# Slot schedule for the first FFN products that the tensor engine begins inside the attention loop

A Trainium2 kernel in raw Bass, reviewed for correctness before it was run.

## The reference

~~~python
import numpy as np
import jax
import jax.numpy as jnp
def _softmax(x, axis=-1):
    return jax.nn.softmax(x, axis=axis)
def _gelu(x):
    return jax.nn.gelu(x, approximate=True)
def _silu(x):
    return jax.nn.silu(x)
def _sigmoid(x):
    return jax.nn.sigmoid(x)
def _layernorm(x, axis=-1, eps=1e-05):
    m = jnp.mean(x, axis=axis, keepdims=True)
    v = jnp.var(x, axis=axis, keepdims=True)
    return (x - m) / jnp.sqrt(v + eps)
def _scatter_add(tgt, idx, src, axis=0):
    return tgt.at[idx].add(src)
def _segment_sum(src, seg, n):
    return jax.ops.segment_sum(src, seg, n)
kernel_name = 'mk_macaron_d1_jaxref_r8_2dfe1f'
def setup_inputs(seed: int=0):
    np.random.seed(seed)
    _w = jnp.asarray
    def _L0_attn_setup():
        import jax, jax.numpy as jnp
        import numpy as np
        HEADS = 16
        DIM_HEAD = 64
        SEG = 64
        THETA = 10000.0
        NEG_INF = -1e+30
        def _rotate_half(t):
            t2 = t.reshape(*t.shape[:-1], t.shape[-1] // 2, 2)
            return jnp.stack((-t2[..., 1], t2[..., 0]), axis=-1).reshape(t.shape)
        key = jax.random.key(seed)
        ks = jax.random.split(key, 4)
        b, n, d = (2, 512, 128)
        dim_inner = HEADS * DIM_HEAD
        seq = jax.random.normal(ks[0], (b, n, d), dtype=jnp.float32)
        g_norm = jnp.ones((d,), dtype=jnp.float32)
        W_qkv = jax.random.normal(ks[1], (d, 3 * dim_inner), dtype=jnp.float32) * d ** (-0.5)
        W_out = jax.random.normal(ks[2], (dim_inner, d), dtype=jnp.float32) * dim_inner ** (-0.5)
        pm = jax.random.normal(ks[3], (2, HEADS, 16, DIM_HEAD), dtype=jnp.float32) * 0.02
        return {'seq': seq, 'g_norm': g_norm, 'W_qkv': W_qkv, 'W_out': W_out, 'pm': pm}
    _L0_attn_in = _L0_attn_setup()
    def _L0_ffn_setup():
        import jax, jax.numpy as jnp
        import numpy as np
        D_MODEL = 128
        N_EXPERTS = 8
        TOP_K = 2
        HIDDEN = 4 * D_MODEL
        key = jax.random.key(seed)
        ks = jax.random.split(key, 6)
        B, S = (2, 256)
        x = jax.random.normal(ks[0], (B, S, D_MODEL), dtype=jnp.float32)
        shared_w1 = jax.random.normal(ks[1], (HIDDEN, D_MODEL), dtype=jnp.float32) * 0.02
        shared_w2 = jax.random.normal(ks[2], (D_MODEL, HIDDEN), dtype=jnp.float32) * 0.02
        experts_w1 = jax.random.normal(ks[3], (N_EXPERTS, HIDDEN, D_MODEL), dtype=jnp.float32) * 0.02
        experts_w2 = jax.random.normal(ks[4], (N_EXPERTS, D_MODEL, HIDDEN), dtype=jnp.float32) * 0.02
        gate_w = jax.random.normal(ks[5], (N_EXPERTS, D_MODEL), dtype=jnp.float32) * 0.02
        return {'x': x, 'shared_w1': shared_w1, 'shared_w2': shared_w2, 'experts_w1': experts_w1, 'experts_w2': experts_w2, 'gate_w': gate_w}
    _L0_ffn_in = _L0_ffn_setup()
    _d = {'L0_attn_seq': _L0_attn_in['seq'], 'L0_attn_g_norm': _L0_attn_in['g_norm'], 'L0_attn_W_qkv': _L0_attn_in['W_qkv'], 'L0_attn_W_out': _L0_attn_in['W_out'], 'L0_attn_pm': _L0_attn_in['pm'], 'L0_ffn_shared_w1': _L0_ffn_in['shared_w1'], 'L0_ffn_shared_w2': _L0_ffn_in['shared_w2'], 'L0_ffn_experts_w1': _L0_ffn_in['experts_w1'], 'L0_ffn_experts_w2': _L0_ffn_in['experts_w2'], 'L0_ffn_gate_w': _L0_ffn_in['gate_w']}
    _x0 = _d['L0_attn_seq']
    _d['L0_attn_seq'] = jax.random.normal(jax.random.fold_in(jax.random.key(seed), 1), (8, 256, 128), dtype=_x0.dtype)
    del _x0
    return _d
def reference(L0_attn_seq, L0_attn_g_norm, L0_attn_W_qkv, L0_attn_W_out, L0_attn_pm, L0_ffn_shared_w1, L0_ffn_shared_w2, L0_ffn_experts_w1, L0_ffn_experts_w2, L0_ffn_gate_w):
    def _L0_attn_ref(seq, g_norm, W_qkv, W_out, pm):
        import jax, jax.numpy as jnp
        import numpy as np
        HEADS = 16
        DIM_HEAD = 64
        SEG = 64
        THETA = 10000.0
        NEG_INF = -1e+30
        def _rotate_half(t):
            t2 = t.reshape(*t.shape[:-1], t.shape[-1] // 2, 2)
            return jnp.stack((-t2[..., 1], t2[..., 0]), axis=-1).reshape(t.shape)
        b, n_tot, dim = seq.shape
        p = pm.shape[2]
        dh = DIM_HEAD
        eps = jnp.asarray(jnp.finfo(seq.dtype).eps, seq.dtype)
        x = seq * jax.lax.rsqrt(jnp.mean(seq * seq, axis=-1, keepdims=True) + eps) * g_norm
        qkv = x @ W_qkv
        q, k, v = jnp.split(qkv, 3, axis=-1)
        def split_heads(t):
            return t.reshape(b, n_tot, HEADS, dh).transpose(0, 2, 1, 3)
        q, k, v = map(split_heads, (q, k, v))
        pos = jnp.arange(n_tot, dtype=seq.dtype)
        inv_freq = 1.0 / THETA ** (jnp.arange(0, dh, 2, dtype=seq.dtype) / dh)
        ang = jnp.repeat(pos[:, None] * inv_freq, 2, axis=-1)
        cos, sin = (jnp.cos(ang), jnp.sin(ang))
        q = q * cos + _rotate_half(q) * sin
        k = k * cos + _rotate_half(k) * sin
        w = n_tot // SEG
        def seg_fold(t):
            return t.reshape(b, HEADS, w, SEG, dh).transpose(0, 2, 1, 3, 4).reshape(b * w, HEADS, SEG, dh)
        q, k, v = map(seg_fold, (q, k, v))
        pmk = jnp.broadcast_to(pm[0], (b * w, HEADS, p, dh))
        pmv = jnp.broadcast_to(pm[1], (b * w, HEADS, p, dh))
        k = jnp.concatenate((pmk, k), axis=-2)
        v = jnp.concatenate((pmv, v), axis=-2)
        scores = jnp.einsum('bhid,bhjd->bhij', q, k) * dh ** (-0.5)
        i = jnp.arange(SEG)[:, None]
        j = jnp.arange(SEG + p)[None, :]
        mask = (j < p) | (j - p <= i)
        scores = jnp.where(mask, scores, NEG_INF)
        attn = jax.nn.softmax(scores, axis=-1)
        out = jnp.einsum('bhij,bhjd->bhid', attn, v)
        out = out.transpose(0, 2, 1, 3).reshape(b * w, SEG, HEADS * dh)
        out = out @ W_out
        return out.reshape(b, n_tot, dim)
    def _L0_ffn_ref(x, shared_w1, shared_w2, experts_w1, experts_w2, gate_w):
        import jax, jax.numpy as jnp
        import numpy as np
        D_MODEL = 128
        N_EXPERTS = 8
        TOP_K = 2
        HIDDEN = 4 * D_MODEL
        B, S, D = x.shape
        T = B * S
        x_flat = x.reshape(T, D)
        shared = jnp.einsum('td,dh->th', x_flat, shared_w1.T)
        shared = jnp.einsum('th,hd->td', jax.nn.silu(shared), shared_w2.T)
        gate_logits = x_flat @ gate_w.T
        top_k_gates, top_k_idx = jax.lax.top_k(gate_logits, TOP_K)
        top_k_gates = jax.nn.softmax(top_k_gates, axis=1)
        gates = jnp.zeros((T, N_EXPERTS), dtype=x.dtype)
        gates = gates.at[jnp.arange(T)[:, None], top_k_idx].set(top_k_gates)
        h = jnp.einsum('td,ehd->teh', x_flat, experts_w1)
        expert_out = jnp.einsum('teh,edh->ted', jax.nn.silu(h), experts_w2)
        selected = jnp.einsum('ted,te->td', expert_out, gates)
        return (shared + selected).reshape(B, S, D)
    x = L0_attn_seq
    x = x + 0.5 * _L0_ffn_ref(_layernorm(x, axis=-1), L0_ffn_shared_w1, L0_ffn_shared_w2, L0_ffn_experts_w1, L0_ffn_experts_w2, L0_ffn_gate_w)
    x = x + _L0_attn_ref(_layernorm(x, axis=-1), L0_attn_g_norm, L0_attn_W_qkv, L0_attn_W_out, L0_attn_pm)
    x = x + 0.5 * _L0_ffn_ref(_layernorm(x, axis=-1), L0_ffn_shared_w1, L0_ffn_shared_w2, L0_ffn_experts_w1, L0_ffn_experts_w2, L0_ffn_gate_w)
    return x
_drawn_inputs = setup_inputs
def setup_inputs(seed=0):
    import zlib
    import numpy as np
    out = dict(_drawn_inputs(seed))
    spreads = {'L0_attn_g_norm': (1.0, 0.2)}
    factors = {'L0_attn_pm': 31.897}
    for name, (base, spread) in spreads.items():
        noise = np.random.default_rng([zlib.crc32(name.encode()), seed]).standard_normal(out[name].shape)
        drawn = base * np.exp(spread * noise) if base else spread * noise
        out[name] = jnp.asarray(drawn.astype(out[name].dtype))
    for name, factor in factors.items():
        out[name] = (out[name] * factor).astype(out[name].dtype)
    return out
~~~

## The kernel before

This version passed the check below.

Parts that the change does not touch are left out, as marked.

~~~python
from contextlib import ExitStack
import concourse.bass as bass
from concourse import mybir
F32 = mybir.dt.float32
F32R = mybir.dt.float32r
BF16 = mybir.dt.bfloat16
ALU = mybir.AluOpType
ACT = mybir.ActivationFunctionType
AX_X = mybir.AxisListType.X
P = 128
N = 512
NT = N // P
HEADS, DH, SEG, PM = 16, 64, 64, 16
HP = HEADS // 2
PAIRS = HP * NT
KEYS = P + PM
OWN = (0, P + 2 * PM)
PERSISTENT = slice(P, P + 2 * PM)
EXPERTS = 8
FE = 1 + EXPERTS
FJ = 4
FC = FE * FJ
LN_EPS = 1e-5
RMS_EPS = 2.0 ** -23
MASKED = -1e30
QK_COLS = 3 * DH
Q_AT = 2 * FE
K_AT = Q_AT + HP * QK_COLS // N
V_AT = K_AT + HP * QK_COLS // N
OUT_AT = V_AT + 2
BLOCKS = OUT_AT + 2
STAGES = 6
AHEAD = 2
LAG = 3
ACT_HI, POOL_HI = (0, 3), (1, 2)
GATES_AT = 3
SR = 4
HR = 3
PR = 3
LEAD = 6
UNITS = 4 * HP
TAIL = LAG + 1
HEAD = 4
BEGUN = 8
BEGUN_AT = (30,31,32,33,34,35,36,37)
T_LAG, AV_LAG = 2, 3
O_LAG = NT - 1 + AV_LAG
W_LAG = O_LAG + 3
ACT_NORMS = UNITS - LEAD
SLOTS = NT * (HP - 1) + W_LAG + 1
PREP = {"stats": 0, "variance": 1, "rstd": 5, "x_hat": 6, "x_hat_rest": 7, "transpose": 10, "split": 10,
        "logits": 14, "copy": 14, "compare": 15, "ties": 16, "rank": 16, "chosen": 17, "centre": 17,
        "tanh": 20, "gates": 20, "gates_t": 24, "gates_split": 24}
LATE = 34
ROWS = range(PREP["logits"])
PREP_END = PREP["gates_split"] + 1
FINISH = {"transpose": 0, "add": 0}
def macaron(nc, x_in, weights, gate_w, g_norm, pm_k, pm_v, rotary, x_out):
    groups = x_in.shape[0] - 1
    ctx = ExitStack()
    with ctx:
        def sb(name, shape, dt=F32):
            return ctx.enter_context(nc.sbuf_tensor(name, shape, dt))
        def sem(name):
            return ctx.enter_context(nc.semaphore(name))
        w_hi = sb("w_hi", [P, BLOCKS * N], F32R)
        w_lo = sb("w_lo", [P, BLOCKS * N], F32R)
        values = sb("values", [P, NT, HEADS * DH])
        k_diag = [sb(f"k_diag{i}", [P, NT, 2 * KEYS]) for i in range(2)]
        hidden = sb("hidden", [P, SR, N])
        h_hi = sb("h_hi", [P, HR, N], F32R)
        h_lo = sb("h_lo", [P, HR, N], F32R)
        scratch = sb("scratch", [P, 4 * N])
        gate_cols = [scratch[:, i * N:(i + 1) * N] for i in range(2)]
        gated = [scratch[:, (2 + i) * N:(3 + i) * N] for i in range(2)]
        q_rot = [scratch[:, i * N:(i + 1) * N] for i in range(2)]
        probs = [scratch[:, 2 * N + i * 2 * KEYS:2 * N + (i + 1) * 2 * KEYS]
                 for i in range(PR)]
        probs_t = sb("probs_t", [P, 2, 2 * P])
        pm_t = [x[0:6 * PM, 2, :] for x in (h_hi, h_lo)]
        pm_parts = sb("pm_parts", [P, 2, 6 * PM], F32R)
        norm_hi = [sb(f"norm_hi{i}", [P, N], F32R) for i in range(3)]
        norm_lo = [sb(f"norm_lo{i}", [P, N], F32R) for i in range(3)]
        gates_t = [sb(f"gates_t{i}", [DH, N], F32R) for i in range(2)]
        x1 = sb("x1", [P, NT, P])
        x2 = sb("x2", [P, NT, P])
        x3 = sb("x3", [P, NT, P])
        x_hat = sb("x_hat", [P, NT, P])
        acc = sb("acc", [P, N])
        tables = sb("tables", [P, 4, N // 2])
        ident = sb("ident", [P, P])
        ident_bf = sb("ident_bf", [P, P], BF16)
        mask_bf = sb("mask_bf", [P, 2 * KEYS], BF16)
        gate_raw = sb("gate_raw", [P, EXPERTS])
        gate_hi = sb("gate_hi", [P, EXPERTS], F32R)
        gate_lo = sb("gate_lo", [P, EXPERTS], F32R)
        pick_raw = sb("pick_raw", [DH, EXPERTS])
        pick = sb("pick", [DH, EXPERTS], F32R)
        below = sb("below", [P, EXPERTS, EXPERTS])
        above = sb("above", [P, EXPERTS, EXPERTS])
        head_rows = sb("head_rows", [P, 2])
        g_col = sb("g_col", [P, 1])
        pmk_sb = sb("pmk_sb", [P, HP, 2 * PM])
        pmv_sb = sb("pmv_sb", [96, HP, P], F32R)
        stats = sb("stats", [P, NT, 6])
        mean_vars = [sb(f"mean_var{i}", [P, NT, 2]) for i in range(2)]
        rstd = sb("rstd", [P, 2, NT])
        minus_half = sb("minus_half", [P, NT])
        logits = sb("logits", [P, NT, EXPERTS])
        top8 = sb("top8", [P, NT, EXPERTS])
        cmp_ge, cmp_gt = (x_hat[:, i:i + NT // 2, :].rearrange("p a (b e j) -> p (a b) e j", e=EXPERTS, j=EXPERTS)
                          for i in (0, NT // 2))
        rank = sb("rank", [P, NT, EXPERTS])
        top_sum = sb("top_sum", [P, NT, 1])
        centred = sb("centred", [P, NT, EXPERTS])
        tanhs = sb("tanhs", [P, NT, EXPERTS])
        gates = sb("gates", [P, NT, EXPERTS])
        neg_max = sb("neg_max", [P, 4, 2])
        row_sum = sb("row_sum", [P, 4, 2])
        row_inv = sb("row_inv", [P, 4, 2])
        warm = sb("warm", [P, 1])
        bank = [ctx.enter_context(nc.psum_tensor(f"bank{i}", [P, N], F32)) for i in range(8)]
        side = bank[7]
        v_bank = (bank[2], bank[3], bank[6])
        ld_x, ld_gate, ld_small, ld_pmv, st_out = sem("ld_x"), sem("ld_gate"), sem("ld_small"), sem("ld_pmv"), sem("st_out")
        ld_w = [sem(f"ld_w{i}") for i in range(STAGES)]
        split_hi, split_lo = sem("split_hi"), sem("split_lo")
        consts_pool, consts_act, consts_dve, pool_self = sem("consts_pool"), sem("consts_act"), sem("consts_dve"), sem("pool_self")
        hid_made, hid_silu, hid_hi_act, hid_hi_pool, hid_lo = (
            sem("hid_made"), sem("hid_silu"), sem("hid_hi_act"), sem("hid_hi_pool"), sem("hid_lo"))
        down_done, y_used, gcols_made, gcols_copied, acc_added = (
            sem("down_done"), sem("y_used"), sem("gcols_made"), sem("gcols_copied"), sem("acc_added"))
        side_made, side_used = sem("side_made"), sem("side_used")
        passed = sem("passed")
        stats_ready, rstd_ready, xhat_ready, norm_hi_ready = (
            sem("stats_ready"), sem("rstd_ready"), sem("xhat_ready"), sem("norm_hi_ready"))
        prep_self, norm_self, centred_ready, tanh_ready, gates_ready, gates_hi_ready = (
            sem("prep_self"), sem("norm_self"), sem("centred_ready"), sem("tanh_ready"), sem("gates_ready"), sem("gates_hi_ready"))
        v_made, v_copied, proj_made, rot_mul, q_ready, k_ready, k_added, rstd_self = (
            sem("v_made"), sem("v_copied"), sem("proj_made"), sem("rot_mul"), sem("q_ready"), sem("k_ready"),
            sem("k_added"), sem("rstd_self"))
        norm_done_act, parts_hi, o_raw = sem("norm_done_act"), sem("parts_hi"), sem("o_raw")
        s_made, max_ready, exp_done, inv_ready, p_ready = (
            sem("s_made"), sem("max_ready"), sem("exp_done"), sem("inv_ready"), sem("p_ready"))
        t_made, t_copied, norm_done, av_done = (
            sem("t_made"), sem("t_copied"), sem("norm_done"), sem("av_done"))
        o_hi, o_lo, wout_done, yatt_copied = sem("o_hi"), sem("o_lo"), sem("wout_done"), sem("yatt_copied")
        def w1(part, e, j):
            return part[:, 2 * e * N + j * P:2 * e * N + (j + 1) * P]
        def w2(part, e, j):
            return part[:, (2 * e + 1) * N + j * P:(2 * e + 1) * N + (j + 1) * P]
        def y_bank(e, f, role):
            odd = f % 2 if isinstance(f, int) else 1 - role // 2
            return bank[4 + (e + odd) % 2][:]
        def wait(eng, s, value):
            if not isinstance(value, int) or value > 0:
                eng.wait_ge(s, value)
        def wait_apart(eng, *waits):
            for s, v in waits:
                wait(eng, s, v)
            eng.sem_inc(passed, 1)
        def program(eng, ffn_slot, ffn, attention, prep, finish, start):
            start()
            def routing(slot):
                at = PREP["logits"] + 2 * slot
                return range(at, at + 2) if slot < 4 else range(PREP["gates_t"], PREP_END) if slot == 5 else range(0)
            prep(ROWS, role=0, n=0, r=0, m=0, src=x1, loads=1)
            def beside_lead_in(slot):
                prep(routing(slot), role=0, n=0, r=0, m=0, src=x1, loads=1)
            ffn(beside_lead_in, f=0, role=0, m=0, before=None, splits=True)
            for c in range(FC, FC + TAIL):
                ffn_slot(c, f=0, role=0)
            finish(None, role=0, m=3, count=0, g=0)
            prep(None, role=1, n=1, r=0, m=4, src=x2)
            def beside_first_attention(slot):
                prep(slot - 3, role=0, n=2, r=1, m=5, src=x1, loads=2)
            attention(a=0, m=4, beside=beside_first_attention, before=None, then=dict(f=1, role=0, m=5))
            with eng.Fori(0, groups - 1) as g:
                def beside_first_ffn(slot):
                    finish(slot - 4, role=1, m=10 * g + 8, count=g, g=g)
                    prep(slot - 7, role=2, n=3 * g + 3, r=2 * g + 2, m=10 * g + 9, src=x3)
                ffn(beside_first_ffn, f=2 * g + 1, role=0, m=10 * g + 5, before="attention", attentions=g + 1)
                def beside_second_ffn(slot):
                    finish(slot - 5, role=0, m=10 * g + 12, count=2 * g + 1, g=g)
                    prep(slot - 7, role=1, n=3 * g + 4, r=g + 1, m=10 * g + 13, src=x2)
                    prep(slot - 11, role=0, n=3 * g + 5, r=2 * g + 3, m=10 * g + 14, src=x1, loads=g + 3)
                ffn(beside_second_ffn, f=2 * g + 2, role=2, m=10 * g + 9, before=dict(f=2 * g + 1, role=0))
                def beside_attention(slot):
                    finish(slot - 4, role=2, m=10 * g + 17, count=2 * g + 2, g=g)
                attention(a=g + 1, m=10 * g + 13, beside=beside_attention, before=dict(f=2 * g + 2, role=2),
                          then=dict(f=2 * g + 3, role=0, m=10 * g + 14))
            g = groups - 1
            finish(None, role=1, m=10 * g + 8, count=g, g=g)
            prep(ROWS, role=2, n=3 * g + 3, r=2 * g + 2, m=10 * g + 9, src=x3)
            def beside_last_ffn(slot):
                prep(routing(slot), role=2, n=3 * g + 3, r=2 * g + 2, m=10 * g + 9, src=x3)
            ffn(beside_last_ffn, f=2 * g + 1, role=2, m=10 * g + 9, before=None, unused=HEAD)
            for c in range(FC, FC + TAIL):
                ffn_slot(c, f=2 * g + 1, role=2, unused=HEAD)
            finish(None, role=2, m=10 * g + 12, count=2 * g + 1, g=g)
        def steps_of(slot, schedule):
            slots = range(PREP_END) if slot is None else slot if isinstance(slot, range) else [slot]
            return [step for step, at in schedule.items() if at in slots]
        block = ctx.enter_context(nc.Block())
        @block.sync
        def _(sp):
            sp.sem_inc(st_out, 16)
            sp.dma_start(x1[:], x_in[0]).then_inc(ld_x, 16)
            sp.dma_start(gate_raw[:], gate_w).then_inc(ld_gate, 16)
            for b, blk in enumerate(split_order()):
                slot = b % STAGES
                if b == blocks_before(1):
                    sp.dma_start(pmv_stage(values), pm_v).then_inc(ld_pmv, 16)
                    for dst, src in ((g_col[:], g_norm), (pmk_sb[:], pm_k), (tables[:], rotary)):
                        sp.dma_start(dst, src).then_inc(ld_small, 16)
                if b >= STAGES:
                    sp.wait_ge(split_lo, b - STAGES + 1)
                sp.dma_start(stage(values, slot), weights[:, blk * N:(blk + 1) * N]).then_inc(ld_w[slot], 16)
            sp.wait_ge(side_used, 4)
            sp.dma_start(x1[:], x_in[1]).then_inc(ld_x, 16)
            with sp.Fori(0, groups - 1) as g:
                wait_apart(sp, (side_used, 10 * g + 13))
                sp.dma_start(x1[:], x_in[2:][g]).then_inc(ld_x, 16)
                wait_apart(sp, (side_used, 10 * g + 18))
                sp.dma_start(x_out[g], x3[:]).then_inc(st_out, 16)
            sp.wait_ge(side_used, 10 * (groups - 1) + 13)
            sp.dma_start(x_out[groups - 1], x3[:]).then_inc(st_out, 16)
            sp.wait_ge(st_out, 16 * (groups + 1))
            sp.wait_ge(ld_x, 16 * (groups + 1))
        @block.tensor
        def _(pe):
            def split3(out, lhs_hi, lhs_lo, rhs_hi, rhs_lo, start, stop):
                nc.tensor.matmul(out, lhs_hi, rhs_hi, start=start, stop=False)
                nc.tensor.matmul(out, lhs_hi, rhs_lo, start=False, stop=False)
                return nc.tensor.matmul(out, lhs_lo, rhs_hi, start=False, stop=stop)
            def start():
                pe.wait_ge(consts_pool, 1)
            def first_product(c, f, role, m, unused=0):
                if c == 0:
                    pe.wait_ge(side_used, m + 1)
                e, j = divmod(c, FJ)
                wait(pe, hid_silu, FC * f + unused + c - 3)
                split3(bank[c % 4][:], w1(w_hi, e, j), w1(w_lo, e, j), norm_hi[role][:],
                       norm_lo[role][:], True, True).then_inc(hid_made, 1)
            def spread_gates(e, f, role, m, attentions):
# ... lines 246 to 274 left out
            def attention(a, m, beside, before, then):
# ... lines 276 to 344 left out
                for s in range(SLOTS):
                    if s < PAIRS:
                        scores(s)
                    if s + LEAD < UNITS:
                        project(s + LEAD)
                    if s in BEGUN_AT:
                        first_product(BEGUN_AT.index(s), **then)
                    if 0 <= s - T_LAG < PAIRS:
                        transpose(s - T_LAG)
# ... lines 354 to 517 left out
        def _(dve):
# ... lines 519 to 643 left out
            LINKS = 5
# ... lines 645 to 860 left out
def kernel(L0_attn_seq, L0_attn_g_norm, L0_attn_W_qkv, L0_attn_W_out, L0_attn_pm,
# ... lines 862 to 900 left out
    for name, a in ins.items():
        arrays[name] = np.ascontiguousarray(a)
        args.append(nc.dram_tensor(name, a.shape, mb.dt.from_np(a.dtype), kind="ExternalInput").ap())
    args.append(nc.dram_tensor("out", shape, mb.dt.float32, kind="ExternalOutput").ap())
# ... lines 905 to 909 left out
~~~

## The change

While the attention pipeline runs its last slots, the tensor engine already issues the first eight up-projection products of the next FFN, so that the FFN starts with its hidden banks full. The new schedule starts these products at slot 27, after the Q and K projections have ended, and places the first four two slots apart. That fills tensor-engine time left free by the projections and takes work out of the crowded tail. The last five products keep their slots.

~~~diff
--- before.py
+++ after.py
@@ -41,9 +41,9 @@
 UNITS = 4 * HP
 TAIL = LAG + 1
 HEAD = 4
 BEGUN = 8
-BEGUN_AT = (30,31,32,33,34,35,36,37)
+BEGUN_AT = (27,29,31,33,34,35,36,37)
 T_LAG, AV_LAG = 2, 3
 O_LAG = NT - 1 + AV_LAG
 W_LAG = O_LAG + 3
 ACT_NORMS = UNITS - LEAD
~~~

## The check

The check is the build for the chip, then a run in the instruction-level simulator with its race detector on. The run must end, and the outputs must be finite and agree with the reference within bounds. The ways it can end:

A. it passes
B. a data race: two accesses to the same memory (SBUF, PSUM or DRAM) that nothing orders, a PSUM bank conflict among them
C. a semaphore race: a wait that different increments can meet, or an increment or clear that is not ordered with a wait and can change what the wait sees
D. deadlock or hang: instructions wait on each other for ever, whether the build finds the cycle, the simulator stops, or the run times out
E. NaN or inf turns up in an output or on the way
F. wrong values: finite, but they differ from the reference by more than the check allows
G. a read of memory that was never written or still holds another tile's data, or an access out of bounds
H. the build refuses the kernel: no space, an operand or instruction that the hardware rules do not allow, or a check of the builder such as low-precision accumulation
I. the chip stops the program with an error

## The review, before the run

**What moves.** Products c = 0, 1, 2 go from slots 30, 31, 32 to 27, 29, 31. Products c = 3..7 stay at 33..37. `BEGUN_AT.index(s)` still yields c = 0..7 in increasing order, and 37 is still the last slot (SLOTS = 4·7 + 9 + 1 = 38). All eight products are issued on every trip.

**Counts.** `hid_made` still gets eight increments, in order. The `hid_silu` wait is FC·f + c − 3. For c = 0..3 it asks only for silus of the previous FFN. For c = 4..7 it asks for silus 0..3 of this FFN at unchanged slots. No count changes, and no new deadlock is visible.

**Operands.** c = 0 waits `side_used, m + 1`, which covers the transposed norm.
- In the first attention, that prep runs at `slot - 3`, so its transpose is at slot 13, well before 27.
- In the loop, it ran beside the second FFN.
- `w_hi` and `w_lo` are resident. Shapes, dtypes and start/stop flags are unchanged.

**PSUM banks.** `first_product` writes `bank[c % 4]`. Its waits cover silus and the norm; neither names any attention reader of banks 0..3. Safety therefore rests on where the slot stands among the other PE waits.

The bank map is partly hidden, but the old order constrains it:
- Transposes run to slot 33, AV to 34 and W_out to 37. In each slot a transpose follows the first product.
- Those three therefore cannot share banks 0..3 with the old schedule, and they fill banks 4, 5 and 6. Bank 7 is `side`.
- Projections and scores are left with banks 0..3.
- The old c = 0 at slot 30 and c = 1 at slot 31 came right after `scores(30)` and `scores(31)`, so those scores were not in banks 0 and 1.
- The natural map is projections in 0 and 1, and scores in 2 and 3 alternating by pair. `v_bank` (2, 3, 6) agrees with this.

**c = 0, bank 0, slot 27.** The last use is projection unit 30 at slot 24, read by the DVE rotation multiply. `scores(28)`, which needs head pair 7, has not yet waited for its rotation. `scores(27)` probably waits for exp(25), which follows max(25) on DVE, after that multiply. This is probably ordered, but less firmly than at slot 30.

**c = 1, bank 1, slot 29.** It follows `scores(28)`, which needs the finished Q and K of head pair 7. All rotation reads are therefore done. Safe.

**c = 2, bank 2, slot 31.** This place deserves the least trust. Pairs 30 and 31 occupy banks 2 and 3.
- With even pairs in bank 2, `scores(30)` was written one slot earlier. DVE's maximum and ACT's exp still have to read it.
- Before the write, slot 31 has issued only `scores(31)`. Its double-buffer wait reaches exp(29).
- The last transpose waited for is `transpose(28)` in slot 30. That also reaches only exp(29).
- At the old slot 32, `transpose(29)` had been passed. Its wait likely explains why the old version was ordered.
- At slot 31 that wait stands behind the product, because `transpose(s - T_LAG)` follows `first_product` in the loop body.
- If pair 31 were the one in bank 2, the overwrite would be immediate.

Either way a PE write meets unread scores with nothing between. The Trainium skill's PSUM page says two engines on one bank and quadrant collide even at different addresses.

**c = 3, bank 3, slot 33.** It follows `transpose(30)` in slot 32. Unchanged.

**SBUF.** `hidden` may also serve attention temporaries. If ACT places its silus from `BEGUN_AT`, an earlier silu(0) could meet a rotation temporary. `HEAD = 4` suggests four silus, at slots unaffected by this change. This cannot be confirmed from the visible code.

**Numerics.** Same products and same order within each accumulation group. Safe.

Chances: A 14%, B 76%, C 2%, D 3%, E 1%, F 3%, G 1%, H 0%, I 0%.

Forecast: B

## The result

The version failed with a data race.

~~~text
PsumBankConflict: PSUM bank conflict (core 0): DVE READ(bank2) and the earlier PE WRITE(bank2) both use PSUM bank 2, partitions 0-31, and nothing orders them: the earlier instruction is PE instruction #685 and engine DVE is only synchronized with PE instructions through #674. Two engines may not access one 2048-byte PSUM bank within the same 32-partition quadrant at the same time, reads included and whether or not their bytes overlap (here partitions 0-127 on PE and 0-127 on DVE): the bank is one single-ported RAM per partition and the hardware does not arbitrate. On trn2 the NEFF runs to completion and NRT reports TRAINIUM_NC_ERROR_TYPE_PSUM_COLLISION (NRT_EXEC_COMPLETED_WITH_ERR, code 1004), a colliding read can return corrupted data and a colliding Activation or DVE write is mostly dropped; measured for every pairing of a PE write, an Activation read or write and a DVE read or write in one block, clean across quadrants and across banks. Order the two with a semaphore wait, or put them on different banks. (neuron-cc's scheduler fences such pairs, in a pass concourse does not run; Tile serializes the accesses to each PSUM bank.)
Prior Instruction I-1125 :  PE Matmult out=[dt.float32@bank2_set:[[512, 128], [1, 512]]] in=[dt.float32r@norm_hi0_set:[[512, 128], [1, 512]], dt.float32r@w_lo_set+256:[[14336, 128], [1, 128]]] start_tensor_calc=False stop_tensor_calc=True tile_size=(128, 128) tile_position=(0, 0)  update:S[hid_made]++1
Current Instruction I-5962 : DVE TensorReduce wait:S[s_made]>=31 out=[dt.float32@neg_max_set+4:[[8, 128], [1, 2]]] in=[dt.float32@bank2_set:[[512, 128], [144, 2], [1, 144]]] op=AluOpType.max axis=AxisListType.X negate=True  update:S[max_ready]++1
~~~

## The repair

A later version passed the same check. Against the failing version:

~~~diff
--- before.py
+++ after.py
@@ -35,20 +35,20 @@
 ACT_HI, POOL_HI = (0, 3), (1, 2)
 GATES_AT = 3
 SR = 4
 HR = 3
 PR = 3
 LEAD = 6
 UNITS = 4 * HP
 TAIL = LAG + 1
 HEAD = 4
-BEGUN = 8
-BEGUN_AT = (27,29,31,33,34,35,36,37)
+BEGUN = 6
+BEGUN_AT = (30,31,32,33,35,37)
 T_LAG, AV_LAG = 2, 3
 O_LAG = NT - 1 + AV_LAG
 W_LAG = O_LAG + 3
 ACT_NORMS = UNITS - LEAD
 SLOTS = NT * (HP - 1) + W_LAG + 1
 PREP = {"stats": 0, "variance": 1, "rstd": 5, "x_hat": 6, "x_hat_rest": 7, "transpose": 10, "split": 10,
         "logits": 14, "copy": 14, "compare": 15, "ties": 16, "rank": 16, "chosen": 17, "centre": 17,
         "tanh": 20, "gates": 20, "gates_t": 24, "gates_split": 24}
 LATE = 34
~~~

## Why

**What the message names.** The PE instruction writes `bank2_set` with the stationary operand `w_lo_set+256` and increments `hid_made`. In `split3` that is the third matmul, the one with `lhs_lo`. In `w1`, offset 256 is `j * P` with j = 2 and e = 0. So this is `first_product` for c = 2, which writes `bank[c % 4]`, bank 2.

The DVE instruction waits `S[s_made]>=31`. It takes a negated maximum over `[144, 2], [1, 144]`, two heads of KEYS = 144 columns, into `neg_max_set+4`. `neg_max` has two columns per row, so this is row 2. With PAIRS = 32, a count of 31 means that pairs 0 to 30 of the first attention have been scored. Pair 30 also gives row 2 if the four rows rotate by pair. DVE is therefore about to read the scores of pair 30 in bank 2.

**How the change causes it.** `scores(30)` is issued in slot 30. With `BEGUN_AT = (27,29,31,33,34,35,36,37)`, c = 2 is issued in slot 31, after `scores(31)` and before `transpose(s - T_LAG)`, which is `transpose(29)`.

The product's own waits do not concern bank 2's attention readers. `pe.wait_ge(side_used, m + 1)` applies to c = 0 only. `wait(pe, hid_silu, FC * f + unused + c - 3)` counts silus of FFN products. Nothing PE had waited for by then covered the maximum of pair 30. In the other direction, DVE's wait covers PE only through #674, and the product ends at #685. Neither side is ordered with the other.

**Why the earlier schedule held.** At slot 32, PE had also gone through the rest of slot 31: `transpose(29)` and the steps after it. `first_product` has the same waits in both versions, and slot 32 has no `scores` call because PAIRS = 32. So, unless hidden lines of the other engines depend on `BEGUN_AT`, the order that the passing run shows must come from those later lines of slot 31. Which of their waits supplies it, and through which chain, is not visible.

**The repair.** `BEGUN_AT = (30,31,32,33,35,37)` puts c = 2 back at slot 32. That entry removes the reported conflict. It cures it rather than hiding it: the write again comes after the waits of slot 31 that ordered it in the earlier passing version.

- c = 0 and c = 1 return to 30 and 31. The message does not name them.
- c = 3 stays at 33 throughout.
- `BEGUN = 6` and the slots 35 and 37 for c = 4 and c = 5 begin fewer products, and begin them later. They do not touch the reported conflict, which is between c = 2 and the maximum of pair 30.

A smaller change aimed at this conflict alone is 31 to 32, giving `(27,29,32,33,34,35,36,37)`. It was not run, and whether it would pass depends also on the open question below.

**Not settled.** Whether c = 0 at slot 27 and c = 1 at slot 29 are ordered against every reader of banks 0 and 1 is open. The run stopped at c = 2 in the first attention without reporting them, which is suggestive only. The ACT exp that should also read pair 30's scores does not appear in the message.

## On a chip

It can fail there too: the Trainium skill's PSUM page says that a PE write meeting a VectorE read in one bank and quadrant is not arbitrated, ends the run with status 1004 and gives the reader mostly wrong data. By the code, even without an exact overlap a product that lands before the maximum is taken replaces the scores of pair 30. The simulator's message names the PE write as the earlier access. Whether either happens on a given run of the chip depends on timing there, which no run above shows.

## The review in hindsight

The forecast was right, and so was the place. The deciding step was asking what PE had already waited for when it reached c = 2 in slot 31: "Either way a PE write meets unread scores with nothing between." The remark that `transpose(s - T_LAG)` stands behind the product in the loop body fits the fact that one slot made the difference, though which wait of slot 31 supplies the order is not visible.

The bank map was worked out from what the old passing schedule allowed, and the message confirms its central point: pair 30 is in bank 2. The depth of the score buffers' waits was inferred from lines that are left out. The run does not confirm this detail, and the conclusion did not need it exactly.

## What to carry to other kernels

When a schedule table moves a PSUM write to an earlier slot, list the last reads and writes of that bank by other engines and look, for each, for the wait that the writing engine passes before the new position. A write may be safe only because of waits that belong to other work in the same loop body, so its place among the calls within the slot matters as much as the slot number. An old schedule that passed with a race detector on suggests which banks were free by which slot, and that can help to reconstruct a bank map, to be confirmed against the code.
